# A change to a kernel

A Trainium2 kernel in raw Bass. Each change is traced through the code before it is run; then its result is given, and at the end why.

## The inputs

From the reference program:

~~~python
kernel_name = 'mk_lm_tower_d2_tok_ids768_r4_7b7ae4'
~~~

The reference program's inputs, by name, type and shape:

~~~text
x: int32 [8, 256]
L0_tok_emb: float32 [8000, 192]
L0_tok_wq: float32 [192, 192]
L0_tok_bq: float32 [192]
L0_tok_wk: float32 [192, 192]
L0_tok_bk: float32 [192]
L0_tok_wv: float32 [192, 192]
L0_tok_bv: float32 [192]
L0_tok_wo: float32 [192, 192]
L0_tok_bo: float32 [192]
L0_tok_w1: float32 [192, 768]
L0_tok_b1: float32 [768]
L0_tok_w2: float32 [768, 192]
L0_tok_b2: float32 [192]
L0_tok_gamma1: float32 [192]
L0_tok_beta1: float32 [192]
L0_tok_gamma2: float32 [192]
L0_tok_beta2: float32 [192]
L0_attn_ln1_g: float32 [8, 192]
L0_attn_ln1_b: float32 [8, 192]
L0_attn_qw: float32 [8, 12, 16, 16]
L0_attn_qb: float32 [8, 12, 16]
L0_attn_kw: float32 [8, 12, 16, 16]
L0_attn_kb: float32 [8, 12, 16]
L0_attn_vw: float32 [8, 12, 16, 16]
L0_attn_vb: float32 [8, 12, 16]
L0_attn_ln2_g: float32 [8, 192]
L0_attn_ln2_b: float32 [8, 192]
L0_attn_w1: float32 [8, 768, 192]
L0_attn_b1: float32 [8, 768]
L0_attn_w2: float32 [8, 192, 768]
L0_attn_b2: float32 [8, 192]
L0_ffn_W1_w: float32 [192, 576]
L0_ffn_W1_b: float32 [576]
L0_ffn_W2_w: float32 [192, 192]
L0_ffn_W2_b: float32 [192]
L0_ffn_r_w: float32 [192, 8]
L0_ffn_r_b: float32 [8]
L0_ffn_fc_w: float32 [8, 192, 768]
L0_ffn_fc_b: float32 [8, 768]
L0_ffn_proj_w: float32 [8, 768, 192]
L0_ffn_proj_b: float32 [8, 192]
L0_ffn_ln1_w: float32 [192]
L0_ffn_ln1_b: float32 [192]
L0_ffn_ln2_w: float32 [192]
L0_ffn_ln2_b: float32 [192]
L1_attn_W_qkv: float32 [192, 576]
L1_attn_W_proj: float32 [192, 192]
L1_attn_b_proj: float32 [192]
L1_ffn_Wg: float32 [192, 4]
L1_ffn_bg: float32 [4]
L1_ffn_W1: float32 [4, 192, 768]
L1_ffn_b1: float32 [4, 768]
L1_ffn_W2: float32 [4, 768, 192]
L1_ffn_b2: float32 [4, 192]
~~~

## The kernel

This version passes the check below. Parts that the changes do not touch are left out, as marked.

~~~python
from contextlib import ExitStack, contextmanager
import numpy as np
import concourse.bass as bass
from concourse import mybir
F32 = mybir.dt.float32
F32R = mybir.dt.float32r
I32 = mybir.dt.int32
ALU = mybir.AluOpType
ACT = mybir.ActivationFunctionType
AX = mybir.AxisListType
B, S, D, F = 8, 256, 192, 768
H, DH = 12, 16
# ... lines 13 to 16 left out
FC = F // P
PAIRS = H // 2
GROUPS = H // 4
# ... lines 20 to 28 left out
    def sem(name):
        taken.append(nc.alloc_semaphore(f"{stage}_{name}"))
        return taken[-1]
# ... lines 32 to 34 left out
class chain:
    def __init__(self, eng, sem, it, per):
        self.eng, self.sem, self.it, self.per, self.done = eng, sem, it, per, 0
    def __call__(self, ins):
        self.done += 1
        ins.then_inc(self.sem, 1)
        self.eng.wait_ge(self.sem, self.it * self.per + self.done)
    def finished(self):
        assert self.done == self.per, (self.done, self.per)
RSQRT_SEED = float(0x5F3759DF)
NEWTON = 3
def norm_stats(nc, dve, link, x, st, mv, rt, var_ready, root_ready, turn, post=False):
# ... lines 47 to 49 left out
    v.memset(rt[:, 5, :], 0.0)
    v.bn_aggr(mv[:, 0, :], st[:, 0, :])
    link(v.bn_aggr(mv[:, 1, :], st[:, 1, :]))
    if post:
        link(v.tensor_scalar(rt[:, 0, :], mv[:, :, 1], 1e-30, None, ALU.max))
    else:
        link(v.tensor_scalar(rt[:, 0, :], mv[:, :, 1], 1e-5, None, ALU.add))
    bits = rt[:, 1, :].bitcast(I32)
    v.tensor_scalar(rt[:, 4, :], rt[:, 0, :], -0.5, None, ALU.mult)
    link(v.tensor_scalar(bits, rt[:, 0, :].bitcast(I32), 1, None, ALU.logical_shift_right))
    v.tensor_scalar(bits, bits, -1.0, RSQRT_SEED, ALU.mult, ALU.add).then_inc(var_ready, 1)
    dve.wait_ge(root_ready, turn)
def root(nc, pool, link, rt, half3, eps, var_ready, root_ready, turn, post):
    g = nc.gpsimd
    pool.wait_ge(var_ready, turn)
    vv, y, s, out, vh = rt[:, 0, :], rt[:, 1, :], rt[:, 2, :], rt[:, 3, :], rt[:, 4, :]
# ... lines 66 to 78 left out
def wait_from(eng, sem, n):
    if isinstance(n, int) and n < 1:
        return
    eng.wait_ge(sem, n)
# ... lines 83 to 89 left out
def attention_stage(nc, name, kind, h, x, wd, cst):
    vit, tok, l1 = kind == "vit", kind == "tok", kind == "l1"
    layers = VIT_LAYERS if vit else 1
    N = layers * B
    mlp = not l1
    proj = not vit
    res = h if l1 else x
    with ExitStack() as ctx:
        def sb(n, shape, dt=F32):
            return ctx.enter_context(nc.sbuf_tensor(f"{name}_{n}", shape, dt))
        sem = ctx.enter_context(semaphores(nc, name))
        ps = ctx.enter_context(nc.psum_tensor(f"{name}_ps", [P, 8, 512], F32))
# ... lines 102 to 112 left out
        b1 = sb("b1", [P, FC])
        w2 = sb("w2", [P, FC, D])
# ... lines 115 to 117 left out
        rt = [sb(f"rt{n}", [P, 6, T]) for n in range(3)]
        xh, xh2, xg = sb("xh", [P, T, D]), sb("xh2", [P, T, D]), sb("xg", [P, T, D])
        xn, xn2 = sb("xn", [P, 2, S]), sb("xn2", [P, 2, S])
# ... lines 121 to 125 left out
        va = sb("va", [P, T, H, 32])
        pt = sb("pt", [P, H, T, S])
        ot = sb("ot", [P, GROUPS, S])
        rcp = sb("rcp", [P, T, H])
        att = sb("att", [P, T, D])
        at = sb("at", [P, 2, S])
        r1, r2 = sb("r1", [P, T, D]), sb("r2", [P, T, D])
        yb = sb("yb", [P, T, D])
        hid = sb("hid", [P, FC, S])
        ln_loaded, w_loaded, wm_loaded = sem("ln1_loaded"), sem("attn_weights_loaded"), sem("mlp_weights_loaded")
        zeroed, cleared = sem("zeroed"), sem("cleared")
# ... lines 137 to 142 stand in the diff
        xhat_ready, xT_done, xn_ready = sem("xhat_ready"), sem("xT_done"), sem("xn_ready")
        v_done, v_ready = sem("v_done"), sem("v_ready")
        proj_done, hm_ready, qk_ready = sem("proj_done"), sem("hm_ready"), sem("qk_ready")
        s_done, mx_done, m_ready = sem("s_done"), sem("mx_done"), sem("m_ready")
        mt_done, q2_ready, st_done = sem("mt_done"), sem("q2_ready"), sem("st_done")
        p_ready, pv_done, oT_ready = sem("p_ready"), sem("pv_done"), sem("oT_ready")
        ot_done, att_ready = sem("ot_done"), sem("att_ready")
        aT_done, aT_ready, op_done, op_read = sem("aT_done"), sem("aT_ready"), sem("op_done"), sem("op_read")
        xhat2_ready, xT2_done, xn2_ready = sem("xhat2_ready"), sem("xT2_done"), sem("xn2_ready")
        h_done, h_ready, y_done, y_read, x_ready = (sem("h_done"), sem("h_ready"), sem("y_done"), sem("y_read"),
                                                    sem("x_ready"))
        ident, identr, maskqk = cst["ident"], cst["identr"], cst["maskqk"]
        half3, eps = cst["newton"][:, 0, :], cst["newton"][:, 1, :]
        def at_unit(t_, u):
            return t_[:, bass.ds((u % B) * T, T), :]
        def at_tile(t_, u, t):
            return t_[:, bass.ds((u % B) * T + t, 1), :].rearrange("p a d -> p (a d)")
        ln_loads = [(ln1, wd["ln1"])] if vit else []
        attn_loads = [(wq, wd["wq"]), (wk, wd["wk"]), (wv, wd["wv"]), (bqk, wd["bqk"]), (bqk_lo, wd["bqk_lo"]),
                      (bv, wd["bv"])]
        if proj:
            attn_loads += [(wo, wd["wo"]), (bo, wd["bo"])]
        mlp_loads = [(w1, wd["w1"]), (b1, wd["b1"]), (w2, wd["w2"]), (b2, wd["b2"])] if mlp else []
        mlp_loads += [(ln2, wd["ln2"])] if vit else []
        mlp_loads += [(gb, wd["gb"])] if tok else []
# ... lines 168 to 171 left out
        def load(sp, loads, l, s):
            for dst, src in loads:
                part = src[bass.ds(l, 1)].rearrange("a p n -> (a p) n")
                flat = dst[:, :] if len(dst.shape) == 2 else (
                    dst[:, :, :].rearrange("p a b -> p (a b)") if len(dst.shape) == 3
                    else dst[:, :, :, :].rearrange("p a b c -> p (a b c)"))
                sp.dma_start(flat[:, 0:src.shape[2]], part).then_inc(s, 16)
        @block.sync
        def _(sp):
# ... lines 181 to 183 left out
            if layers > 1:
                with sp.Fori(1, layers) as l:
                    sp.wait_ge(xn_ready, l * B * 2)
                    load(sp, ln_loads, l, ln_loaded)
                    sp.wait_ge(qk_ready, l * B * PAIRS)
                    sp.wait_ge(v_ready, l * B)
                    load(sp, attn_loads, l, w_loaded)
                    sp.wait_ge(y_read, l * B)
                    load(sp, mlp_loads, l, wm_loaded)
                sp.wait_ge(ln_loaded, NL * layers)
            sp.wait_ge(w_loaded, NA * layers)
            if mlp:
# ... lines 196 to 212 stand in the diff
        @block.tensor
        def _(pe):
            mm, tr = nc.tensor.matmul, nc.tensor.transpose
            def transposes(src, bank):
                for t in range(T):
                    for c, k in KC:
                        last = tr(ps[0:k, bank, c * S + t * P:c * S + (t + 1) * P],
                                  src[:, t, c * P:c * P + k], ident[:, :])
                return last
            def project(u, p):
                if p == 0:
                    pe.wait_ge(w_loaded, loads_of(u, NA))
                    pe.wait_ge(xn_ready, 2 * u + 2)
                wait_from(pe, qk_ready, u * PAIRS + p)
                for i, w in enumerate((wq, wk)):
                    out = ps[:, 2, i * S:(i + 1) * S]
                    if vit:
                        r, c = SLOT * ((p // 2) % 2), p // 4
                        last = mm(out, w[r:r + SLOT, 0, p, :], xn[r:r + SLOT, c, :], start=True, stop=True)
                    else:
                        for c, k in KC:
                            last = mm(out, w[0:k, c, p, :], xn[0:k, c, :], start=(c == 0), stop=(c == 1))
                last.then_inc(proj_done, 1)
            def scores(u, p):
                pe.wait_ge(qk_ready, u * PAIRS + p + 1)
                wait_from(pe, q2_ready, u * PAIRS + p)
                for a in range(2):
                    wait_from(pe, mx_done, u * H + 2 * (p - 1) + a + 1)
# ... lines 241 to 250 left out
            def scores_t(u, p):
                pe.wait_ge(q2_ready, u * PAIRS + p + 1)
                for a in range(2):
                    hd, r = 2 * p + a, SLOT * a
                    wait_from(pe, p_ready, u * H + hd - 1)
# ... lines 256 to 260 left out
            def weighted(u, g):
                if g == 0:
                    pe.wait_ge(v_ready, u + 1)
                pe.wait_ge(p_ready, u * H + 4 * g + 4)
                wait_from(pe, oT_ready, u * GROUPS + g)
                for t in range(T):
                    for j in range(4):
                        hd = 4 * g + j
                        last = mm(ps[32 * j:32 * j + 32, 6, 0:S], va[:, t, hd, :], pt[:, hd, t, :],
                                  start=(t == 0), stop=(t == T - 1), skip_group_check=True)
# ... lines 271 to 284 stand in the diff
                                      start=True, stop=True)
                        else:
                            last = mm(out, lhs, wv[0:k, c, :], start=(c == 0), stop=(c == 1))
                last.then_inc(v_done, 1)
            def output_t(u):
# ... lines 290 to 296 stand in the diff
                last.then_inc(ot_done, 1)
            def normed_t(u):
                pe.wait_ge(att_ready, u + 1)
                transposes(att, 5).then_inc(aT_done, 1)
            def project_out(u):
                pe.wait_ge(aT_ready, 2 * u + 2)
                for t in range(T):
                    for c, k in KC:
                        last = mm(ps[:, 7, t * D:(t + 1) * D], at[0:k, c, t * P:(t + 1) * P], wo[0:k, c, :],
                                  start=(c == 0), stop=(c == 1))
# ... lines 307 to 318 stand in the diff
                    for c, k in KC:
                        last = mm(ps[:, 5 + 2 * (m % 2), 0:S], w1[0:k, c, m * P:(m + 1) * P], xn2[0:k, c, :],
                                  start=(c == 0), stop=(c == 1))
                    last.then_inc(h_done, 1)
            def mlp_down(u, t):
                pe.wait_ge(h_ready, (u + 1) * FC)
                for m in range(FC):
                    last = mm(ps[:, 5, t * D:(t + 1) * D], hid[:, m, t * P:(t + 1) * P], w2[:, m, :],
                              start=(m == 0), stop=(m == FC - 1))
                last.then_inc(y_done, 1)
            def body(i):
# ... lines 330 to 348 stand in the diff
                        scores_t(i, s - 1)
                    if s == 0 and prev:
                        scores_t(i - 1, PAIRS - 1)
                    if s < PAIRS - 2 and now:
                        project(i, s + 2)
                    if s == PAIRS - 1 and nxt:
# ... lines 355 to 376 stand in the diff
            project(0, 1)
            turns(pe, N, body)
        @block.scalar
        def _(act):
            go = nc.scalar.activation
            def input_scaled(u):
                if vit:
                    act.wait_ge(ln_loaded, loads_of(u, NL))
# ... lines 385 to 391 stand in the diff
                        go(dst, src, ACT.Copy).then_inc(xn_ready, 1)
            def parts(u, p):
                if p == 0:
                    act.wait_ge(w_loaded, loads_of(u, NA))
                act.wait_ge(proj_done, u * PAIRS + p + 1)
# ... lines 397 to 400 left out
            def exps(u, p):
                for a in range(2):
                    hd = 2 * p + a
                    act.wait_ge(st_done, u * H + hd + 1)
                    wait_from(act, pv_done, u * GROUPS + hd // 4 - GROUPS + 1)
                    go(pt[:, hd, :, :].rearrange("p t s -> p (t s)"), ps[:, 3 + a, :], ACT.Exp,
                       scale=SCALE).then_inc(p_ready, 1)
            def out_t(u, g):
                act.wait_ge(pv_done, u * GROUPS + g + 1)
                wait_from(act, ot_done, u)
                go(ot[:, g, :], ps[:, 6, 0:S], ACT.Copy).then_inc(oT_ready, 1)
            def normed(u):
                act.wait_ge(aT_done, u + 1)
                for c, k in KC:
                    go(at[0:k, c, :], ps[0:k, 5, c * S:(c + 1) * S], ACT.Copy).then_inc(aT_ready, 1)
            def mlp_input_scaled(u):
# ... lines 417 to 423 stand in the diff
                        go(dst, src, ACT.Copy).then_inc(xn2_ready, 1)
            def hidden(u):
                for m in range(FC):
                    act.wait_ge(h_done, u * FC + m + 1)
                    go(hid[:, m, :], ps[:, 5 + 2 * (m % 2), 0:S], ACT.Relu if tok else ACT.Gelu,
                       bias=b1[:, m:m + 1]).then_inc(h_ready, 1)
            def body(i):
                loop = not isinstance(i, int)
# ... lines 432 to 437 stand in the diff
                        exps(i - 1, PAIRS - 1)
                    if s < PAIRS - 2 and now:
# ... lines 440 to 457 stand in the diff
            parts(0, 0)
            parts(0, 1)
            turns(act, N, body)
        @block.vector
        def _(dve):
            v = nc.vector
            def stats(link, n, src):
                post = n == 2 or (tok and n == 1)
                r = rt[n]
                v.memset(r[:, 5, :], 0.0)
                v.bn_stats(st[:, n, 0, :], src(0))
                link(v.bn_stats(st[:, n, 1, :], src(1)))
# ... lines 470 to 480 left out
            def normed(n, dst, src, u, link=None):
                dve.wait_ge(root_ready[n], u + 1)
                if link is not None:
                    link(v.reciprocal(rt[n][:, 3, :], rt[n][:, 3, :]))
                for t in range(T):
                    last = v.tensor_scalar(dst[:, t, :], src(t), mv[:, n, t, 0:1], rt[n][:, 3, t:t + 1],
                                           ALU.subtract, ALU.mult)
                return last
            def affine(link, n, dst, src, out, k):
                for t in range(T):
                    last = v.tensor_tensor(dst[:, t, :], src[:, t, :], gb[:, k, :], ALU.mult)
                link(last)
                for t in range(T):
                    last = v.tensor_tensor(out(t), dst[:, t, :], gb[:, k + 1, :], ALU.add)
                return last
# ... lines 496 to 501 stand in the diff
                wait_from(dve, xT_done, u)
                if tok:
                    v.tensor_scalar(xh[:, :, :], at_unit(res, u), 1.0, None, ALU.mult).then_inc(xhat_ready, 1)
                else:
                    normed(0, xh, lambda t: at_tile(res, u, t), u).then_inc(xhat_ready, 1)
            def values(u):
                if layers > 1:
                    dve.wait_ge(w_loaded, loads_of(u, NA))
                dve.wait_ge(v_done, u + 1)
# ... lines 511 to 517 stand in the diff
                if p == 0:
                    dve.wait_ge(w_loaded, loads_of(u, NA))
                dve.wait_ge(hm_ready, u * PAIRS + p + 1)
                wait_from(dve, st_done, u * H + 2 * (p - 2))
                for i in range(2):
                    last = v.scalar_tensor_tensor(out=qk[:, p % 3, i, :], in0=ps[:, 2, i * S:(i + 1) * S],
# ... lines 524 to 526 left out
            def maxima(u, p):
                for a in range(2):
                    dve.wait_ge(s_done, u * H + 2 * p + a + 1)
                    v.tensor_reduce(mx[:, p % 2, a, :], ps[:, a, :].rearrange("p (t s) -> p t s", t=T),
                                    AX.X, ALU.max).then_inc(mx_done, 1)
                dve.wait_ge(mx_done, u * H + 2 * p + 2)
# ... lines 533 to 536 left out
                v.tensor_scalar(hi, m, -1.0, None, ALU.mult).then_inc(mb_step, 1)
                dve.wait_ge(mb_step, u * PAIRS + p + 1)
                v.scalar_tensor_tensor(out=lo, in0=m, scalar=-1.0, in1=hi, op0=ALU.mult,
                                       op1=ALU.subtract).then_inc(m_ready, 1)
            def with_max(u, p):
                dve.wait_ge(mt_done, u * PAIRS + p + 1)
# ... lines 543 to 549 stand in the diff
                heads = lambda t: ps[:, 5 + 2 * t, 0:GROUPS * P].rearrange("p (h c) -> p h c", h=H)
                for t in range(T):
                    last = v.reciprocal(rcp[:, t, :], heads(t)[:, :, DH])
                link(last)
                for t in range(T):
# ... lines 555 to 566 stand in the diff
                wait_from(dve, xT2_done, u)
                normed(1, xh2, lambda t: at_tile(x, u, t), u).then_inc(xhat2_ready, 1)
            def projected(u):
                link = chain(dve, y_step, u, 1 if l1 else 6)
                dve.wait_ge(op_done, u + 1)
                for t in range(T):
                    last = v.tensor_tensor(r1[:, t, :], ps[:, 7, t * D:(t + 1) * D], bo[:, :], ALU.add)
                link(last)
                if l1:
                    v.tensor_tensor(at_unit(res, u), at_unit(res, u), r1[:, :, :], ALU.add).then_inc(op_read, 1)
                else:
                    link(v.tensor_tensor(r1[:, :, :], at_unit(res, u), r1[:, :, :], ALU.add))
                    stats(link, 1, lambda t: r1[:, t, :])
                link.finished()
            def projected_normed(u):
                link = chain(dve, out2_step, u, 3)
                dve.wait_ge(wm_loaded, NM)
                link(normed(1, xg, lambda t: r1[:, t, :], u, link))
                wait_from(dve, xT2_done, u)
                affine(link, 1, xg, xg, lambda t: xh2[:, t, :], 0).then_inc(xhat2_ready, 1)
                dve.wait_ge(xhat2_ready, u + 1)
# ... lines 588 to 603 stand in the diff
                    stats(link, 2, lambda t: r2[:, t, :])
                    link.finished()
            def mlp_normed(u):
                link = chain(dve, out3_step, u, 4)
                link(normed(2, r2, lambda t: r2[:, t, :], u, link))
                link(affine(link, 2, r2, r2, lambda t: at_tile(h, u, t), 2))
                link.finished()
            def body(i):
                loop = not isinstance(i, int)
                now, nxt = loop or i < N, loop or i + 1 < N
                prev, old = loop or 1 <= i <= N, loop or i >= 2
# ... lines 615 to 646 stand in the diff
            v.memset(va[:, :, :, DH:DH + 1].rearrange("p t h c -> p (t h) c"), 1.0).then_inc(cleared, 1)
            input_stats(0)
            input_normed(0)
            stack(0, 0)
            stack(0, 1)
            turns(dve, N, body)
def embedding_stage(nc, x, a, cst):
    with ExitStack() as ctx:
        sem = ctx.enter_context(semaphores(nc, "emb"))
# ... lines 656 to 699 left out
def glue_stage(nc, name, h, x, cst, add):
    with ExitStack() as ctx:
        sem = ctx.enter_context(semaphores(nc, name))
# ... lines 703 to 705 left out
        rt = ctx.enter_context(nc.sbuf_tensor(f"{name}_rt", [P, 6, T], F32))
# ... lines 707 to 712 left out
        def _(pool):
            half3, eps = cst["newton"][:, 0, :], cst["newton"][:, 1, :]
            with pool.Fori(0, B) as b:
                link = chain(pool, pool_steps, b, root_steps(False))
                root(nc, pool, link, rt, half3, eps, var_ready, root_ready, b + 1, False)
                link.finished()
        @block.vector
        def _(dve):
            v = nc.vector
            with dve.Fori(0, B) as b:
                link = chain(dve, steps, b, 7)
# ... lines 724 to 728 left out
                norm_stats(nc, dve, link, r, st, mv, rt, var_ready, root_ready, b + 1)
                for t in range(T):
                    last = v.tensor_scalar(x[:, bass.ds(b * T + t, 1), :].rearrange("p a d -> p (a d)"), r[:, t, :],
                                           mv[:, t, 0:1], rt[:, 3, t:t + 1], ALU.subtract, ALU.mult)
# ... lines 733 to 735 left out
                else:
                    last = v.memset(rt[:, 5, :], 0.0)
                link(last)
                link.finished()
def channel_attention_stage(nc, x, wd, cst, scratch):
    with ExitStack() as ctx:
        def sb(n, shape, dt=F32):
            return ctx.enter_context(nc.sbuf_tensor(f"ca_{n}", shape, dt))
        sem = ctx.enter_context(semaphores(nc, "ca"))
        ps = ctx.enter_context(nc.psum_tensor("ca_ps", [P, 8, 512], F32))
# ... lines 746 to 748 left out
        xh, xn = sb("xh", [P, T, D]), sb("xn", [P, 2, S])
# ... lines 750 to 755 left out
        xhat_ready, xT_done, xn_ready = sem("xhat_ready"), sem("xT_done"), sem("xn_ready")
# ... lines 757 to 763 left out
        def _(sp):
# ... lines 765 to 767 left out
            with sp.Fori(0, B) as b:
                sp.wait_ge(o_ready, 2 * b + 2)
                for c, k in KC:
                    dst = scratch[bass.ds(b, 1), c * P:c * P + k, :].rearrange("a c n -> (a c) n")
                    sp.dma_start(dst, osb[0:k, c, :]).then_inc(stored, 16)
# ... lines 773 to 775 left out
        def _(pe):
            mm, tr = nc.tensor.matmul, nc.tensor.transpose
            pe.wait_ge(loaded, 48)
            with pe.Fori(0, B) as b:
                pe.wait_ge(xhat_ready, b + 1)
                for t in range(T):
                    for c, k in KC:
                        last = tr(ps[0:k, 7, c * S + t * P:c * S + (t + 1) * P], xh[:, t, c * P:c * P + k], ident[:, :])
                last.then_inc(xT_done, 1)
                pe.wait_ge(xn_ready, 2 * b + 2)
                for t in range(T):
                    for c, k in KC:
                        last = mm(ps[:, t, 0:2 * D], xn[0:k, c, t * P:(t + 1) * P], w[0:k, c, 0:2 * D],
                                  start=(c == 0), stop=(c == 1))
                last.then_inc(qk_done, 1)
                for o, n in KC:
                    for c, k in KC:
                        last = mm(ps[0:n, 2 + o, 0:S], w[0:k, c, 2 * D + o * P:2 * D + o * P + n], xn[0:k, c, :],
# ... lines 794 to 811 left out
        def _(act):
            go = nc.scalar.activation
            act.wait_ge(loaded, 48)
            with act.Fori(0, B) as b:
                act.wait_ge(xT_done, b + 1)
                for c, k in KC:
                    go(xn[0:k, c, :], ps[0:k, 7, c * S:(c + 1) * S], ACT.Copy).then_inc(xn_ready, 1)
# ... lines 819 to 833 left out
        def _(dve):
            v = nc.vector
            dve.wait_ge(loaded, 48)
            with dve.Fori(0, B) as b:
                link = chain(dve, dch, b, 3)
                v.tensor_copy(xh[:, :, :], x[:, bass.ds(b * T, T), :]).then_inc(xhat_ready, 1)
# ... lines 840 to 862 left out
def channel_projection_stage(nc, x, wd, cst, scratch):
    with ExitStack() as ctx:
        def sb(n, shape, dt=F32):
            return ctx.enter_context(nc.sbuf_tensor(f"cp_{n}", shape, dt))
        sem = ctx.enter_context(semaphores(nc, "cp"))
        ps = ctx.enter_context(nc.psum_tensor("cp_ps", [P, 8, 512], F32))
        a2 = sb("a2", [P, B * T, D])
        w, bo = sb("w", [P, 2, D]), sb("bo", [P, D])
        xh, xn, r = sb("xh", [P, T, D]), sb("xn", [P, 2, S]), sb("r", [P, T, D])
        loaded, dch = sem("loaded"), sem("vector_chain")
        xhat_ready, xT_done, xn_ready = sem("xhat_ready"), sem("xT_done"), sem("xn_ready")
        op_done, x_ready = sem("op_done"), sem("x_ready")
# ... lines 875 to 884 left out
        def _(pe):
            mm, tr = nc.tensor.matmul, nc.tensor.transpose
            pe.wait_ge(loaded, 48)
            with pe.Fori(0, B) as b:
                pe.wait_ge(xhat_ready, b + 1)
                for t in range(T):
                    for c, k in KC:
                        last = tr(ps[0:k, 7, c * S + t * P:c * S + (t + 1) * P], xh[:, t, c * P:c * P + k], ident[:, :])
                last.then_inc(xT_done, 1)
                pe.wait_ge(xn_ready, 2 * b + 2)
                for t in range(T):
                    for c, k in KC:
                        last = mm(ps[:, 1, t * D:(t + 1) * D], xn[0:k, c, t * P:(t + 1) * P], w[0:k, c, :],
# ... lines 898 to 900 left out
        def _(act):
            with act.Fori(0, B) as b:
                act.wait_ge(xT_done, b + 1)
                for c, k in KC:
                    nc.scalar.activation(xn[0:k, c, :], ps[0:k, 7, c * S:(c + 1) * S], ACT.Copy).then_inc(xn_ready, 1)
        @block.vector
        def _(dve):
            v = nc.vector
            dve.wait_ge(loaded, 48)
            with dve.Fori(0, B) as b:
                link = chain(dve, dch, b, 1)
                v.tensor_copy(xh[:, :, :], a2[:, bass.ds(b * T, T), :]).then_inc(xhat_ready, 1)
# ... lines 913 to 917 left out
                v.tensor_tensor(xt, xt, r[:, :, :], ALU.add).then_inc(x_ready, 1)
                dve.wait_ge(x_ready, b + 1)
                link.finished()
def global_norm_stage(nc, name, x, h, wd, cst):
    N = B * S * D
    with ExitStack() as ctx:
        def sb(n, shape, dt=F32):
            return ctx.enter_context(nc.sbuf_tensor(f"{name}_{n}", shape, dt))
        sem = ctx.enter_context(semaphores(nc, name))
        ps = ctx.enter_context(nc.psum_tensor(f"{name}_ps", [P, 2, 512], F32))
# ... lines 928 to 932 left out
        rt = sb("rt", [P, 6, T])
# ... lines 934 to 954 left out
        def _(pool):
            nc.gpsimd.memset(ones[:, :], 1.0).then_inc(ones_ready, 1)
            half3, eps = cst["newton"][:, 0, :], cst["newton"][:, 1, :]
            link = chain(pool, pch, 0, root_steps(False))
            root(nc, pool, link, rt, half3, eps, var_ready, root_ready, 1, False)
            link.finished()
        @block.vector
        def _(dve):
            v = nc.vector
            link = chain(dve, dch, 0, 7 + (1 if h is not None else 0))
# ... lines 965 to 967 left out
            link(v.tensor_scalar(stat[:, 0:1], ps[:, 0, 0:1], 1.0 / N, None, ALU.mult))
# ... lines 969 to 971 left out
            for t in range(T):
                last = v.tensor_scalar(rt[:, 0, t:t + 1], ps[:, 1, 0:1], 1.0 / (N - 1), 1e-12, ALU.mult, ALU.add)
            link(last)
            bits = rt[:, 1, :].bitcast(I32)
            v.tensor_scalar(rt[:, 4, :], rt[:, 0, :], -0.5, None, ALU.mult)
            link(v.tensor_scalar(bits, rt[:, 0, :].bitcast(I32), 1, None, ALU.logical_shift_right))
            v.tensor_scalar(bits, bits, -1.0, RSQRT_SEED, ALU.mult, ALU.add).then_inc(var_ready, 1)
            dve.wait_ge(root_ready, 1)
            link(v.tensor_scalar(flat, flat, rt[:, 3, 0:1], None, ALU.mult))
# ... lines 981 to 987 left out
def gate_stage(nc, x, wd, cst, vals, picks):
    E = MOE_E
    with ExitStack() as ctx:
        def sb(n, shape, dt=F32):
            return ctx.enter_context(nc.sbuf_tensor(f"gate_{n}", shape, dt))
        sem = ctx.enter_context(semaphores(nc, "gate"))
        ps = ctx.enter_context(nc.psum_tensor("gate_ps", [P, 8, 512], F32))
        rw, rb, iota = sb("rw", [P, 2, E]), sb("rb", [P, E]), sb("iota", [P, E])
        ones = sb("ones", [P, P])
        xh, xn = sb("xh", [P, T, D]), sb("xn", [P, 2, S])
# ... lines 998 to 1001 left out
        ones_ready, xhat_ready, xT_done, xn_ready = sem("ones_ready"), sem("xhat_ready"), sem("xT_done"), sem("xn_ready")
# ... lines 1003 to 1016 left out
        def _(pe):
# ... lines 1018 to 1020 left out
            with pe.Fori(0, B) as b:
                pe.wait_ge(xhat_ready, b + 1)
                for t in range(T):
                    for c, k in KC:
                        last = tr(ps[0:k, 7, c * S + t * P:c * S + (t + 1) * P], xh[:, t, c * P:c * P + k], ident[:, :])
                last.then_inc(xT_done, 1)
                pe.wait_ge(xn_ready, 2 * b + 2)
                for t in range(T):
                    for c, k in KC:
                        last = mm(ps[:, 0, t * E:(t + 1) * E], xn[0:k, c, t * P:(t + 1) * P], rw[0:k, c, :],
# ... lines 1031 to 1037 left out
        def _(act):
            with act.Fori(0, B) as b:
                act.wait_ge(xT_done, b + 1)
                for c, k in KC:
                    nc.scalar.activation(xn[0:k, c, :], ps[0:k, 7, c * S:(c + 1) * S], ACT.Copy).then_inc(xn_ready, 1)
# ... lines 1043 to 1046 left out
        def _(dve):
            v = nc.vector
            dve.wait_ge(loaded, 48)
            with dve.Fori(0, B) as b:
                v.tensor_copy(xh[:, :, :], x[:, bass.ds(b * T, T), :]).then_inc(xhat_ready, 1)
# ... lines 1052 to 1057 left out
            link = chain(dve, dch, 0, 14)
# ... lines 1059 to 1078 left out
def expert_stage(nc, name, x, dst, n, func, wd, cst, moe):
    with ExitStack() as ctx:
        def sb(nm, shape, dt=F32):
            return ctx.enter_context(nc.sbuf_tensor(f"{name}_{nm}", shape, dt))
        sem = ctx.enter_context(semaphores(nc, name))
        ps = ctx.enter_context(nc.psum_tensor(f"{name}_ps", [P, 8, 512], F32))
        w1, w2 = sb("w1", [P, n, 2 * F]), sb("w2", [P, n, FC * D])
        b1, b2 = sb("b1", [P, n, FC]), sb("b2", [P, n, D])
        xh, xn = sb("xh", [P, T, D]), sb("xn", [P, 2, S])
        hid = sb("hid", [P, 2, FC, S])
        yb = sb("yb", [P, T, D])
# ... lines 1090 to 1093 left out
        xhat_ready, xT_done, xn_ready = sem("xhat_ready"), sem("xT_done"), sem("xn_ready")
# ... lines 1095 to 1126 left out
        def _(pe):
# ... lines 1128 to 1130 left out
            with pe.Fori(0, B) as b:
                pe.wait_ge(xhat_ready, b + 1)
                for t in range(T):
                    for c, k in KC:
                        last = tr(ps[0:k, 7, c * S + t * P:c * S + (t + 1) * P], xh[:, t, c * P:c * P + k], ident[:, :])
                last.then_inc(xT_done, 1)
                pe.wait_ge(xn_ready, 2 * b + 2)
                if not moe:
                    for t in range(T):
                        for c, k in KC:
                            last = mm(ps[:, 6, t * n:(t + 1) * n], xn[0:k, c, t * P:(t + 1) * P], wg[0:k, c, :],
                                      start=(c == 0), stop=(c == 1))
                    last.then_inc(lg_done, 1)
                def up(j):
                    wait_weights(pe, j, b)
                    w = w1[:, j, :].rearrange("p (c f) -> p c f", c=2)
                    for q in range(FC):
                        i = j * FC + q
                        if i >= 2:
                            pe.wait_ge(h_ready, b * n * FC + i - 1)
                        for c, k in KC:
                            last = mm(ps[:, q % 2, 0:S], w[0:k, c, q * P:(q + 1) * P], xn[0:k, c, :],
                                      start=(c == 0), stop=(c == 1))
                        last.then_inc(h_done, 1)
                def down(j):
                    if j >= 2:
                        pe.wait_ge(acc_ready, b * n + j - 1)
                    w = w2[:, j, :].rearrange("p (q d) -> p q d", q=FC)
                    for t in range(T):
                        for q in range(FC):
                            if t == 0:
                                pe.wait_ge(h_ready, b * n * FC + j * FC + q + 1)
                            last = mm(ps[:, 2 + 2 * (j % 2) + t, 0:D], hid[:, j % 2, q, t * P:(t + 1) * P], w[:, q, :],
                                      start=(q == 0), stop=(q == FC - 1))
# ... lines 1165 to 1171 left out
        def _(act):
            go = nc.scalar.activation
            with act.Fori(0, B) as b:
                act.wait_ge(xT_done, b + 1)
                for c, k in KC:
                    go(xn[0:k, c, :], ps[0:k, 7, c * S:(c + 1) * S], ACT.Copy).then_inc(xn_ready, 1)
                for j in range(n):
# ... lines 1179 to 1181 left out
                    for q in range(FC):
                        act.wait_ge(h_done, b * n * FC + j * FC + q + 1)
                        go(hid[:, j % 2, q, :], ps[:, q % 2, 0:S], func, bias=b1[:, j, q:q + 1]).then_inc(h_ready, 1)
        @block.vector
        def _(dve):
# ... lines 1187 to 1189 left out
            with dve.Fori(0, B) as b:
                link = chain(dve, dch, b, n + (0 if moe else 5))
                v.tensor_copy(xh[:, :, :], x[:, bass.ds(b * T, T), :]).then_inc(xhat_ready, 1)
# ... lines 1193 to 1205 left out
                for j in range(n):
                    dve.wait_ge(y_done, b * n + j + 1)
                    wait_weights(dve, j, b)
                    for t in range(T):
                        last = v.tensor_tensor(yb[:, t, :], ps[:, 2 + 2 * (j % 2) + t, 0:D], b2[:, j, :], ALU.add)
                    link(last)
                    for t in range(T):
                        dt = dst[:, bass.ds(b * T + t, 1), :].rearrange("p a d -> p (a d)")
                        co = (moe[0][:, j, bass.ds(b, 1)] if moe else hot[:, t, j:j + 1])
                        last = v.scalar_tensor_tensor(out=dt, in0=yb[:, t, :], scalar=co, in1=dt, op0=ALU.mult,
# ... lines 1216 to 1219 left out
def store_stage(nc, h, out):
    with nc.semaphore("out_stored") as stored, nc.Block() as block:
        @block.sync
        def _(sp):
            dst = out.rearrange("b s d -> (b s) d").rearrange("(n p) d -> p n d", p=P)
            sp.dma_start(dst, h[:, :, :]).then_inc(stored, 16)
            sp.wait_ge(stored, 16)
def lm_tower(nc, a, out, upto="all"):
    part = lambda prefix: {k[len(prefix):]: v for k, v in a.items() if k.startswith(prefix)}
    with ExitStack() as ctx:
        def sb(n, shape, dt=F32):
            return ctx.enter_context(nc.sbuf_tensor(n, shape, dt))
# ... lines 1232 to 1236 left out
        scratch = nc.dram_tensor("channel_attention", [B, D, S], F32, kind="Internal").ap()
        embedding_stage(nc, x, a, cst)
        attention_stage(nc, "tok", "tok", h, x, part("tok_"), cst)
        glue_stage(nc, "to_vit", h, x, cst, False)
        attention_stage(nc, "vit", "vit", h, x, part("vit_"), cst)
        glue_stage(nc, "to_ffn", h, x, cst, True)
        if upto != "h2":
# ... lines 1244 to 1250 left out
            if upto != "h3":
                attention_stage(nc, "l1", "l1", h, x, part("l1_"), cst)
# ... lines 1253 to 1268 left out
def hidden_rows(w):
    lead, n = w.shape[:-2], w.shape[-1]
    w = w.reshape(lead + (FC, P, n))
    return np.ascontiguousarray(np.moveaxis(w, -3, -2)).reshape(lead + (P, FC * n))
# ... lines 1273 to 1305 left out
def block_diagonal(w):
    out = np.zeros((w.shape[0], D, D), np.float32)
    for hd in range(H):
        out[:, hd * DH:(hd + 1) * DH, hd * DH:(hd + 1) * DH] = w[:, hd].transpose(0, 2, 1)
    return out
def pack(i):
# ... lines 1312 to 1331 left out
    n["tok_b1"], n["tok_b2"] = one(f[t + "b1"].reshape(FC, P).T), one(spread(f[t + "b2"]))
# ... lines 1333 to 1343 left out
    n["vit_b1"], n["vit_b2"] = f[t + "b1"].reshape(L, FC, P).transpose(0, 2, 1), spread(f[t + "b2"])
# ... lines 1345 to 1364 left out
    n["moe_b1"], n["moe_b2"] = f[t + "fc_b"].reshape(MOE_E, FC, P).transpose(0, 2, 1), spread(f[t + "proj_b"])
    t = "L1_ffn_"
    n["ex_w1"], n["ex_w2"] = rows(f[t + "W1"]), hidden_rows(f[t + "W2"])
    n["ex_b1"], n["ex_b2"] = f[t + "b1"].reshape(L1_E, FC, P).transpose(0, 2, 1), spread(f[t + "b2"])
# ... lines 1369 to 1382 left out
~~~

## The check

Each version is built for the chip and then run in the instruction-level simulator with its race detector on. The run must end, and the outputs must be finite and agree with the reference within bounds. A version can fail by a data race, a semaphore race, a deadlock, NaN or inf, wrong values, a read of memory that it has not written, or a refusal by the build. The simulator fills memory that was never written with NaN and refuses most reads of bytes that still belong to an earlier tile.

## Change 1, to the kernel above

~~~diff
--- before.py
+++ after.py
@@ -137,6 +137,7 @@
         ln1_step, mb_step, out_step, y_step, pool_step = (sem("ln1_step"), sem("mb_step"), sem("out_step"),
                                                           sem("y_step"), sem("pool_step"))
         last_step, pool2_step, pool3_step = sem("last_norm_step"), sem("pool2_step"), sem("pool3_step")
+        att_added = sem("att_added")
         out2_step, out3_step, h1_kept = sem("h1_step"), sem("result_step"), sem("h1_kept")
         var_ready = [sem(f"var_ready{n}") for n in range(3)]
         root_ready = [sem(f"root_ready{n}") for n in range(3)]
@@ -196,17 +197,27 @@
                 sp.wait_ge(wm_loaded, NM * layers)
         @block.gpsimd
         def _(pool):
+            def add(u, src, ready, added):
+                pool.wait_ge(ready, u + 1)
+                nc.gpsimd.tensor_tensor(at_unit(x, u), at_unit(x, u), src[:, :, :], ALU.add).then_inc(added, 1)
             def norm(n, step, u, post):
                 link = chain(pool, step, u, root_steps(post))
                 root(nc, pool, link, rt[n], half3, eps, var_ready[n], root_ready[n], u + 1, post)
                 link.finished()
             def body(i):
-                if not tok and (not isinstance(i, int) or i + 1 < N):
+                loop = not isinstance(i, int)
+                if not tok and (loop or i + 1 < N):
                     norm(0, pool_step, i + 1, False)
-                if tok and (not isinstance(i, int) or i >= 2):
+                if tok and (loop or i >= 2):
                     norm(2, pool3_step, i - 2, True)
-                if mlp and (not isinstance(i, int) or 1 <= i <= N):
+                if vit and (loop or i >= 2):
+                    add(i - 2, yb, y_read, x_ready)
+                if vit and (loop or 1 <= i <= N):
+                    add(i - 1, att, att_ready, att_added)
+                if mlp and (loop or 1 <= i <= N):
                     norm(1, pool2_step, i - 1, tok)
+            if vit:
+                nc.gpsimd.memset(rt[1][:, 5, :], 0.0).then_inc(x_ready, B)
             if not tok:
                 norm(0, pool_step, 0, False)
             turns(pool, N, body)
@@ -271,14 +282,13 @@
                 last.then_inc(pv_done, 1)
             def input_t(u):
                 pe.wait_ge(xhat_ready, u + 1)
-                wait_from(pe, att_ready, u - 1)
-                transposes(xh, 5).then_inc(xT_done, 1)
+                wait_from(pe, v_ready, u)
+                transposes(xh, 6).then_inc(xT_done, 1)
             def values(u):
-                if l1:
-                    wait_from(pe, op_read, u - 1)
+                wait_from(pe, oT_ready, u * GROUPS)
                 for t in range(T):
                     for c, k in KC:
-                        out = ps[:, 7, t * D:(t + 1) * D]
+                        out = ps[:, 6, t * D:(t + 1) * D]
                         lhs = xn[0:k, c, t * P:(t + 1) * P]
                         if vit:
                             last = mm(out[:, c * P:c * P + k], lhs, wv[0:k, c, c * P:c * P + k],
@@ -290,7 +300,8 @@
                 pe.wait_ge(oT_ready, (u + 1) * GROUPS)
                 if mlp:
                     wait_from(pe, y_read, u)
-                wait_from(pe, v_ready, u + 2 if not isinstance(u, int) or u + 1 < N else N)
+                if l1:
+                    wait_from(pe, op_read, u)
                 for t in range(T):
                     for g in range(GROUPS):
                         last = tr(ps[:, 5 + 2 * t, g * P:(g + 1) * P], ot[:, g, t * P:(t + 1) * P], ident[:, :])
@@ -307,12 +318,13 @@
                 last.then_inc(op_done, 1)
             def mlp_input_t(u):
                 pe.wait_ge(xhat2_ready, u + 1)
-                transposes(xh2, 7).then_inc(xT2_done, 1)
+                pe.wait_ge(oT_ready, (u + 2) * GROUPS - 1 if not isinstance(u, int) or u + 2 <= N
+                           else N * GROUPS)
+                transposes(xh2, 6).then_inc(xT2_done, 1)
             def mlp_up(u, chunks):
                 if 0 in chunks:
                     pe.wait_ge(wm_loaded, loads_of(u, NM))
                     pe.wait_ge(xn2_ready, 2 * u + 2)
-                    pe.wait_ge(xn_ready, 2 * u + 6 if not isinstance(u, int) else 2 * min(u + 3, N))
                 for m in chunks:
                     if m >= 2:
                         pe.wait_ge(h_ready, u * FC + m - 1)
@@ -330,19 +342,18 @@
                 loop = not isinstance(i, int)
                 now, nxt = loop or i < N, loop or i + 1 < N
                 prev, old = loop or 1 <= i <= N, loop or i >= 2
+                mlp_old = old and mlp
                 for s in range(PAIRS):
+                    if s == (1 if tok else 0) and mlp_old:
+                        mlp_input_t(i - 2)
                     if now:
                         scores(i, s)
-                    if s == 0 and old and mlp:
-                        mlp_input_t(i - 2)
-                    if s == 1 and old and mlp:
-                        mlp_up(i - 2, range(FC // 2, FC))
+                    if s == 1 and mlp_old:
+                        mlp_up(i - 2, range(0 if tok else FC // 2, FC))
                     if s == 2 and now:
                         values(i)
-                    if s == 3 and prev:
-                        output_t(i - 1)
-                    if s == 4 and prev and proj:
-                        project_out(i - 1)
+                    if s == 3 and mlp_old:
+                        mlp_down(i - 2, 1)
                     if s == 4 and nxt:
                         input_t(i + 1)
                     if s > 0 and now:
@@ -355,22 +366,24 @@
                         project(i + 1, 1)
                     if s == 1 and prev:
                         weighted(i - 1, 2)
-                    if s == 3 and now:
-                        weighted(i, 0)
+                    if s == 4 and prev:
+                        output_t(i - 1)
                     if s == 5 and now:
                         weighted(i, 1)
-                    if s == 2 and old and mlp:
-                        mlp_down(i - 2, 1)
+                    if s == 5 and prev and proj:
+                        project_out(i - 1)
                     if now:
                         max_rows(i, s)
-                    if s == 0 and old and mlp:
+                    if s == 0 and mlp_old and not tok:
                         mlp_up(i - 2, range(0, FC // 2))
-                    if s == 1 and old and mlp:
+                    if s == 2 and mlp_old:
                         mlp_down(i - 2, 0)
-                    if s == 3 and prev and proj:
+                    if s == 4 and prev and proj:
                         normed_t(i - 1)
                     if s == 4 and nxt:
                         project(i + 1, 0)
+                    if s == 4 and now:
+                        weighted(i, 0)
             pe.wait_ge(cleared, 1)
             input_t(0)
             project(0, 0)
@@ -385,7 +398,7 @@
                 act.wait_ge(xT_done, u + 1)
                 wait_from(act, proj_done, u * PAIRS)
                 for c, k in KC:
-                    src, dst = ps[0:k, 5, c * S:(c + 1) * S], xn[0:k, c, :]
+                    src, dst = ps[0:k, 6, c * S:(c + 1) * S], xn[0:k, c, :]
                     if vit:
                         go(dst, src, ACT.Identity, bias=ln1[0:k, c, 1:2], scale=ln1[0:k, c, 0:1]).then_inc(xn_ready, 1)
                     else:
@@ -417,7 +430,7 @@
                 act.wait_ge(wm_loaded, loads_of(u, NM))
                 act.wait_ge(xT2_done, u + 1)
                 for c, k in KC:
-                    src, dst = ps[0:k, 7, c * S:(c + 1) * S], xn2[0:k, c, :]
+                    src, dst = ps[0:k, 6, c * S:(c + 1) * S], xn2[0:k, c, :]
                     if vit:
                         go(dst, src, ACT.Identity, bias=ln2[0:k, c, 1:2], scale=ln2[0:k, c, 0:1]).then_inc(xn2_ready, 1)
                     else:
@@ -432,6 +445,13 @@
                 now, nxt = loop or i < N, loop or i + 1 < N
                 prev, old = loop or 1 <= i <= N, loop or i >= 2
                 for s in range(PAIRS):
+                    if s == 0 and old and vit:
+                        mlp_input_scaled(i - 2)
+                    if s == 1 and old and tok:
+                        mlp_input_scaled(i - 2)
+                        hidden(i - 2)
+                    if s == 4 and nxt:
+                        input_scaled(i + 1)
                     if s > 0 and now:
                         exps(i, s - 1)
                     if s == 0 and prev:
@@ -440,18 +460,16 @@
                         parts(i, s + 2)
                     if s == PAIRS - 1 and nxt:
                         parts(i + 1, 1)
-                    if s == 0 and old and mlp:
-                        mlp_input_scaled(i - 2)
+                    if s == 0 and old and vit:
                         hidden(i - 2)
                     if s == 1 and prev:
                         out_t(i - 1, 2)
-                    if s == 3 and now:
-                        out_t(i, 0)
-                    if s == 3 and prev and proj:
+                    if s == 4 and prev and proj:
                         normed(i - 1)
                     if s == 4 and nxt:
-                        input_scaled(i + 1)
                         parts(i + 1, 0)
+                    if s == 4 and now:
+                        out_t(i, 0)
                     if s == 5 and now:
                         out_t(i, 1)
             input_scaled(0)
@@ -496,6 +514,8 @@
             def input_stats(u):
                 if not tok:
                     link = chain(dve, ln1_step, u, 4)
+                    if vit:
+                        dve.wait_ge(x_ready, u + 1)
                     stats(link, 0, lambda t: at_tile(res, u, t))
                     link.finished()
             def input_normed(u):
@@ -511,7 +531,7 @@
                 wait_from(dve, pv_done, u * GROUPS)
                 for t in range(T):
                     last = v.tensor_tensor(va[:, t, :, 0:DH],
-                                           ps[:, 7, t * D:(t + 1) * D].rearrange("p (h d) -> p h d", h=H),
+                                           ps[:, 6, t * D:(t + 1) * D].rearrange("p (h d) -> p h d", h=H),
                                            bv[:, :].rearrange("p (h d) -> p h d", h=H), ALU.add)
                 last.then_inc(v_ready, 1)
             def stack(u, p):
@@ -543,7 +563,7 @@
                 wait_from(dve, st_done, u * H + 2 * (p - 1))
                 v.tensor_tensor(q2[:, p % 2, :], ps[:, 0, 0:S], qk[:, p % 3, 0, :], ALU.add).then_inc(q2_ready, 1)
             def output(u):
-                link = chain(dve, out_step, u, 2 if vit else 1)
+                link = chain(dve, out_step, u, 1)
                 dve.wait_ge(ot_done, u + 1)
                 if proj:
                     wait_from(dve, aT_done, u)
@@ -555,12 +575,10 @@
                     last = v.tensor_tensor(att[:, t, :].rearrange("p (h d) -> p h d", h=H), heads(t)[:, :, 0:DH],
                                            rcp[:, t, :].unsqueeze(2).to_broadcast([P, H, DH]), ALU.mult)
                 last.then_inc(att_ready, 1)
-                if vit:
-                    dve.wait_ge(att_ready, u + 1)
-                    link(v.tensor_tensor(at_unit(x, u), at_unit(x, u), att[:, :, :], ALU.add))
                 link.finished()
             def output_stats(u):
                 link = chain(dve, y_step, u, 4)
+                dve.wait_ge(att_added, u + 1)
                 stats(link, 1, lambda t: at_tile(x, u, t))
                 link.finished()
             def output_normed(u):
@@ -588,16 +606,15 @@
                 v.tensor_scalar(at_unit(x, u), xh2[:, :, :], 1.0, None, ALU.mult).then_inc(h1_kept, 1)
                 link.finished()
             def mlp_out(u):
+                if vit:
+                    dve.wait_ge(x_ready, u + B)
                 dve.wait_ge(y_done, T * (u + 1))
                 dve.wait_ge(wm_loaded, loads_of(u, NM))
                 for t in range(T):
                     last = v.tensor_tensor(yb[:, t, :], ps[:, 5, t * D:(t + 1) * D], b2[:, :], ALU.add)
                 last.then_inc(y_read, 1)
-                dve.wait_ge(y_read, u + 1)
-                if vit:
-                    v.tensor_tensor(at_unit(x, u), at_unit(x, u), yb[:, :, :], ALU.add).then_inc(x_ready, 1)
-                    dve.wait_ge(x_ready, u + 1)
-                else:
+                if tok:
+                    dve.wait_ge(y_read, u + 1)
                     link = chain(dve, last_step, u, 5)
                     dve.wait_ge(h1_kept, u + 1)
                     link(v.tensor_tensor(r2[:, :, :], at_unit(x, u), yb[:, :, :], ALU.add))
@@ -615,32 +632,32 @@
                 for s in range(PAIRS):
                     if now:
                         maxima(i, s)
+                    if s == 4 and prev:
+                        output(i - 1)
                     if s == 2 and now:
                         values(i)
-                    if s == 3 and prev:
-                        output(i - 1)
                     if now:
                         with_max(i, s)
+                    if s == 0 and old and tok:
+                        projected_normed(i - 2)
                     if s == 0 and nxt:
                         input_stats(i + 1)
                     if s == 1 and nxt:
                         input_normed(i + 1)
-                    if s == 2 and old and mlp:
+                    if s == 3 and old and mlp:
                         mlp_out(i - 2)
-                    if s == 3 and old and tok:
+                    if s == 4 and old and tok:
                         mlp_normed(i - 2)
-                    if s == 4 and prev and proj:
-                        projected(i - 1)
                     if s == 4 and prev and vit:
                         output_stats(i - 1)
                     if s == 5 and prev and vit:
                         output_normed(i - 1)
+                    if s == 5 and prev and proj:
+                        projected(i - 1)
                     if s < PAIRS - 2 and now:
                         stack(i, s + 2)
                     if s >= PAIRS - 2 and nxt:
                         stack(i + 1, s + 2 - PAIRS)
-                    if s == 5 and prev and tok:
-                        projected_normed(i - 1)
             v.memset(mb[:, :, :, :].rearrange("p a t c -> p (a t c)").bitcast(F32), 0.0)
             v.memset(va[:, :, :, :].rearrange("p t h c -> p (t h c)"), 0.0).then_inc(zeroed, 1)
             dve.wait_ge(zeroed, 1)
~~~

### Trace

1. Hunks in order.
- A semaphore `att_added` is allocated.
- Pool gains `add`, which writes `x` from `yb` or `att`. It also gains a memset of `rt[1][:, 5, :]` that adds B=8 to `x_ready`.
- PE: `input_t` and `values` move to bank 6, and the waits of `output_t` change. `mlp_input_t` moves to bank 6 with an `oT_ready` wait, and `mlp_up` drops its `xn_ready` wait.
- The PE body is reordered, with `output_t` at s=4, `project_out` at s=5, `weighted(i,0)` at s=4 and `mlp_down` at s=2 and s=3.
- ACT reads bank 6 in `input_scaled` and `mlp_input_scaled`, and its body is reordered.
- DVE: `input_stats` waits `x_ready`, `values` reads bank 6, and `output` loses its add and one link. `output_stats` waits `att_added`, and `mlp_out` loses its vit add and gains an `x_ready` wait. The body is reordered, with `projected_normed(i-2)` at s=0.

2. Does `x_ready` count correctly? The memset gives 8. `input_stats(u)` waits u+1, so units 0 to 7 need only the memset. Unit 8 waits 9, which is `add(0, yb)`, the previous layer's value of the same slot. `mlp_out(u)` waits u+8: u=0 needs the memset, u=1 needs `add(0)`, and u=N-1 needs the add of N-2. Those are exactly the reads of `yb` that must end before the overwrite. The Pool memset and the DVE memset of `rt[1][:, 5, :]` are ordered, since DVE passes `x_ready` in `input_stats(0)` before any `stats(link, 1, ...)`.

3. Is the two-step update of `x` ordered? For unit 3, `att` is added in Pool body 4 and `yb` in body 5. The second waits `y_read >= 4`. DVE increments that after `output_stats(3)` waited `att_added >= 4`, so the first add had completed. DVE's read of `x` in `output_normed(3)` precedes `xhat2_ready`, which leads through PE and `y_done` to `y_read`. The read by `input_normed(3)` leads through `xhat_ready` to `att_ready`. Overwriting `att` in `output(4)` follows the `att_added` wait of `output_stats(3)`. These orders rest on semaphores, not Pool queue order. Both operands are fp32 in SBUF, which GpSimd may use.

4. Does `out_step` still balance? `output` calls `link` once, for the reciprocals, and the chain length is 1. `output_stats` keeps 4.

5. Bank 6, middle trip i=5, vit.
- s=0: `mlp_input_t(3)` waits `oT_ready >= 14`, which is `out_t(4, 1)`. ACT reads the bank, and `mlp_up(3, 0..2)` waits `xn2_ready >= 8`.
- s=1: `weighted(4, 2)` writes after that, then `out_t(4, 2)` makes 15.
- s=2: `values(5)` waits 15.
- s=4: `input_t(6)` waits `v_ready >= 6`. `project(6, 0)` waits `xn_ready >= 14`, and only then does `weighted(5, 0)` write. `out_t(5, 0)` makes 16.
- s=5: `weighted(5, 1)` waits 16.
- The next `mlp_input_t(4)` waits 17.

No access overlaps another.

6. Bank 6 at the ends. `input_t(0)` is read before `project(0, 0)` passes `xn_ready >= 2`, so `values(0)` is safe without its skipped wait. At i=N-1 there is no `input_t`, and `weighted(N-1, 0)` waits `v_ready >= N`. At i=N `mlp_input_t(N-2)` waits 3N-1, reached in body N-1. At i=N+1 it waits 3N, reached at s=1 of body N. For tok, `mlp_input_t` sits at s=1, and the whole `mlp_up` waits `xn2_ready` before `weighted(i-1, 2)`.

7. Banks 5 and 7. `mlp_up(i-2)` follows `xhat2_ready >= i-1`. In vit that comes after `output(i-2)` read the heads. In tok it comes after `projected(i-2)` read bank 7, because `projected_normed(i-2)` is later on DVE. `mlp_down` waits `h_ready >= 6(u+1)`, so ACT has left both banks. Nothing else touches bank 5 between the two downs. `output_t(i-1)` waits `y_read >= i-1`, from `mlp_out(i-2)` at s=3. `normed_t` waits `att_ready`. In l1 `op_read >= u` protects bank 7, and bank 5 is covered because `project_out(u-1)` waited `aT_ready`.

8. Can vit deadlock? PE opens body i waiting on `output_normed(i-2)`, issued in DVE body i-1 at s=5. Pool body i-1 serves `norm(0, i)` (DVE s=0), `add(i-3, yb)` (s=3), `add(i-2, att)` (s=4), then `norm(1, i-2)`. DVE produces in that same order. On ACT, s=0 runs `mlp_input_scaled`, `exps(i-1, 5)`, `parts(i, 2)`, then `hidden`. PE reaches the second half of `mlp_up` after `scores(i, 1)`, which needs `with_max(i, 0)`; `max_rows(i, 0)` precedes the first half. There is no loop.

9. s=3 and s=4. `mlp_out(i-2)` needs `y_done`; PE issues the second down after `scores(i, 3)`, whose `q2_ready` is from s=2. At s=4 DVE runs `maxima`, then `output(i-1)` before `with_max(i, 4)`. PE issues `output_t(i-1)` before `max_rows(i, 4)`. Its preceding `scores_t(i, 3)` needs `with_max(i, 3)` and exps from s=3. `input_t(i+1)` needs `values(i)` from s=2. ACT starts with `input_scaled(i+1)`, matching PE, and `normed` comes before `parts(i+1, 0)`, matching `normed_t` before `project(i+1, 0)`. That project waits `qk_ready >= 6i+6`, which is `stack(i, 5)` at the end of DVE s=3.

10. tok and l1 order. `projected(i-1)` at s=5 feeds Pool's `norm(1, i-1)`, last in its body, and `projected_normed(i-1)` takes it at s=0 of the next body. `norm(2, i-2)` matches `mlp_out` at s=3 and `mlp_normed` at s=4. `r1` and `rt[1]` are reused only after `projected_normed`. The last unit is handled at i=N+1, where `old` holds. ACT's `hidden` at s=1 meets `mlp_up` before `scores_t(i, 0)`, so neither blocks the other.

11. Is the last `add(N-1, yb)` complete before the next stage reads `x`? No engine waits for that `x_ready` value now. The lines of `semaphores` and the Block exit are not shown. However, the printed l1 path also leaves its final `op_read` increment, on a write of `h`, without a later wait, and that version passes. This supports a completing block end but does not prove it.

12. Weight reloads: SP waits `y_read`, `qk_ready`, `v_ready` and `xn_ready`, whose producers still follow the last reads. `project(lB, 0)` needs loads released by `stack(lB-1, 5)` and `values(lB-1)`, both earlier.

13. `then_inc(x_ready, B)` adds 8 from a compute instruction. The Trainium skill's overview says compute semaphores increment by 1, so a refusal is conceivable. The GpSimd page does not give a limit on the amount. It remains a residual risk.

14. Weighing: no race, cycle or wrong count appears in the printed code. The riskiest new access is Pool's write of `x` beside DVE's reads, closed by `dve.wait_ge(att_added, u + 1)` and `dve.wait_ge(x_ready, u + 1)`. What remains is the final unawaited add and the increment of 8. The forecast is a pass.

Verdict before the run: it passes the check (chance of passing: 82 in 100).

### Result

The version passed the check.

## Why change 1 passed

A near version deadlocked:

~~~text
DeadlockException: Deadlock detected!
simulate(): machine quiescent with 30 timeline(s) still parked — deadlock:
  core 0 I-1614: parked on SemWait { wait: SyncWait { sync_type: semaphore, id: 140, ant_name: Some("tok_ot_done"), wait_mode: sem_ge_imm, wait_value: Some(1), wait_reg: None }, receive_overhead_ns: 8 }
  core 0 I-181: parked on SemWait { wait: SyncWait { sync_type: semaphore, id: 118, ant_name: Some("tok_var_ready1"), wait_mode: sem_ge_imm, wait_value: Some(1), wait_reg: None }, receive_overhead_ns: 35 }
[cut]
~~~

From that version to this one:

~~~diff
--- before.py
+++ after.py
@@ -217,4 +217,6 @@
                 if mlp and (loop or 1 <= i <= N):
                     norm(1, pool2_step, i - 1, tok)
+            if vit:
+                nc.gpsimd.memset(rt[1][:, 5, :], 0.0).then_inc(x_ready, B)
             if not tok:
                 norm(0, pool_step, 0, False)
@@ -281,5 +283,5 @@
             def input_t(u):
                 pe.wait_ge(xhat_ready, u + 1)
-                wait_from(pe, oT_ready, (u - 1) * GROUPS + 1)
+                wait_from(pe, v_ready, u)
                 transposes(xh, 6).then_inc(xT_done, 1)
             def values(u):
@@ -365,6 +367,4 @@
                     if s == 1 and prev:
                         weighted(i - 1, 2)
-                    if s == 3 and now:
-                        weighted(i, 0)
                     if s == 4 and prev:
                         output_t(i - 1)
@@ -383,4 +383,6 @@
                     if s == 4 and nxt:
                         project(i + 1, 0)
+                    if s == 4 and now:
+                        weighted(i, 0)
             pe.wait_ge(cleared, 1)
             input_t(0)
@@ -463,10 +465,10 @@
                     if s == 1 and prev:
                         out_t(i - 1, 2)
-                    if s == 3 and now:
-                        out_t(i, 0)
                     if s == 4 and prev and proj:
                         normed(i - 1)
                     if s == 4 and nxt:
                         parts(i + 1, 0)
+                    if s == 4 and now:
+                        out_t(i, 0)
                     if s == 5 and now:
                         out_t(i, 1)
@@ -514,5 +516,5 @@
                     link = chain(dve, ln1_step, u, 4)
                     if vit:
-                        wait_from(dve, x_ready, u - B + 1)
+                        dve.wait_ge(x_ready, u + 1)
                     stats(link, 0, lambda t: at_tile(res, u, t))
                     link.finished()
@@ -606,5 +608,5 @@
             def mlp_out(u):
                 if vit:
-                    wait_from(dve, x_ready, u)
+                    dve.wait_ge(x_ready, u + B)
                 dve.wait_ge(y_done, T * (u + 1))
                 dve.wait_ge(wm_loaded, loads_of(u, NM))
~~~

The easiest place to break was ACT's `out_t`, whose line `wait_from(act, ot_done, u)` lets `ot[:, g, :]` be overwritten only after `output_t(u-1)` has read it. PE issues `input_t(i + 1)` before `output_t(i - 1)` at s=4.

In the near version `input_t(2)`, in body 1, waited `oT_ready >= 4`. The fourth increment is `out_t(1, 0)`, which waits `ot_done >= 1`. That increment comes from `output_t(0)`, which sat behind `input_t(2)` in PE's program order. That is a cycle.

The message fits: `tok_ot_done` is parked at 1. The waiter is likely ACT's `out_t(1, 0)` or DVE's `output(0)`, since both wait for 1. Pool's `tok_var_ready1` wait at 1 is likely downstream, because `projected(0)` follows `output(0)` on DVE.

The passing version breaks the cycle with `wait_from(pe, v_ready, u)`. `input_t(2)` then needs `values(1)`, which DVE issues at s=2, and `xhat_ready >= 3`, from `input_normed(2)` at s=1. Bank 6 stays ordered because `weighted(i, 0)` moved behind `project(i + 1, 0)`, whose `pe.wait_ge(xn_ready, 2 * u + 2)` shows that ACT has read the transposes. `out_t(i, 0)` moved with it, after `normed(i - 1)`.

The deciding rule comes from the code and the message: a wait must not depend on an instruction queued behind it.

The trace in hindsight. The forecast was right. Steps 5 and 9 decided it: bank 6 passes from `values(5)` to `input_t(6)` on `v_ready >= 6`, and `input_t(i+1)` needs `values(i)` from s=2. The counts 14, 15, 16 and 17 recompute. The gap is that no step tested `wait_from(act, ot_done, u)` in `out_t`, the wait that closed the near version's cycle. The result settles the doubts of steps 11 and 13 for this check only: the final unawaited add and the increment of `B` were accepted. On a chip, not run. Step 11 rested on left-out lines and an inference from the l1 path.

To carry over. When a shared PSUM bank gets a new user guarded by another engine's counter, follow that counter's producer through its own waits, here `ot_done` inside `out_t`, and check that none needs an instruction queued behind the new wait.
